# A change to a kernel

A Trainium2 kernel in raw Bass. Each change is traced through the code before it is run; then its result is given, and at the end why.

## The inputs

The reference program's inputs, by name, type and shape:

~~~text
x: float32 [12500, 32]
src: int32 [400000]
dst: int32 [400000]
edge_attr_10: float32 [400000, 10]
edge_attr_3: float32 [400000, 3]
edge_attr_32: float32 [400000, 32]
edge_weight: float32 [400000]
L1_gnn_u: float32 [1, 4]
L1_gnn_m1_g1: float32 [64]
L1_gnn_m1_b1: float32 [64]
L1_gnn_m1_w1: float32 [64, 64]
L1_gnn_m1_c1: float32 [64]
L1_gnn_m1_g2: float32 [64]
L1_gnn_m1_b2: float32 [64]
L1_gnn_m1_w2: float32 [64, 64]
L1_gnn_m1_c2: float32 [64]
L1_gnn_m1_g3: float32 [64]
L1_gnn_m1_b3: float32 [64]
L1_gnn_m1_w3: float32 [64, 64]
L1_gnn_m1_c3: float32 [64]
L1_gnn_m2_g1: float32 [96]
L1_gnn_m2_b1: float32 [96]
L1_gnn_m2_w1: float32 [96, 96]
L1_gnn_m2_c1: float32 [96]
L1_gnn_m2_g2: float32 [96]
L1_gnn_m2_b2: float32 [96]
L1_gnn_m2_w2: float32 [96, 96]
L1_gnn_m2_c2: float32 [96]
L1_gnn_m2_g3: float32 [96]
L1_gnn_m2_b3: float32 [96]
L1_gnn_m2_w3: float32 [96, 32]
L1_gnn_m2_c3: float32 [32]
L2_gnn_w: float32 [4, 32, 32]
L2_gnn_fc_w: float32 [1, 64]
L2_gnn_fc_b: float32 [1]
L2_gnn_bias: float32 [32]
L3_gnn_fc1_w1: float32 [10, 16]
L3_gnn_fc1_w2: float32 [16, 512]
L3_gnn_fc2_w1: float32 [10, 16]
L3_gnn_fc2_w2: float32 [16, 384]
~~~

## The kernel

This version passes the check below. Parts that the changes do not touch are left out, as marked.

~~~python
from contextlib import ExitStack
import numpy as np
import concourse.bass as bass
from concourse import mybir
P = 128
T = 5
SLOTS = 5
N, E, F = 12500, 400000, 32
NB = -(-N // P)
NP = NB * P
GROUPS = E // (P * T)
ITERS = GROUPS // SLOTS
# ... lines 13 to 21 left out
AX = mybir.AxisListType
EPS = 1e-5
SPAN = 16
STRIPS = 3
VT = 294
VR = VT * P
SCAN = VT // STRIPS
LONG = STRIPS * P
assert VR >= NP + E // SPAN and SCAN * STRIPS == VT and SCAN <= P
ONE, FULL = 1, 16
# ... lines 32 to 41 left out
def rep(ap, axis, n):
    a = ap.unsqueeze(axis)
    shape = list(a.shape)
    shape[axis] = n
    return a.broadcast_to(shape)
# ... lines 47 to 78 left out
def half_window_of(nc, eng, m, s, g):
    eng.sem_inc(s["windows"], 1)
# ... lines 81 to 87 left out
    before = further + GROUPS - 1
    dve.wait_ge(s[last], ONE + before + n)
def split_visits_dve(nc, dve, m, s, g, acc, width):
    first, n, further = half_window_of(nc, dve, m, s, g)
    before = further + g
    def add(k, at):
        dve.wait_ge(s["summed"], ONE + before + k + 1)
        dve.wait_ge(s["gained"], ONE + before + k)
        nc.vector.tensor_reduce(m["joined"][:, :], m["ps"][7][:, 0:PIECES * width].rearrange("p (k w) -> p w k", k=PIECES), AX.X, ALU.add
                                ).then_inc(s["added"], 1)
        dve.wait_ge(s["added"], ONE + before + k + 1)
        block = acc[:, bass.ds(at * width, width)]
        nc.vector.tensor_tensor(block, block, m["joined"][:, :], ALU.add).then_inc(s["gained"], 1)
# ... lines 101 to 106 left out
    before = further + g
# ... lines 108 to 141 left out
def stage_windows(nc, m, s):
    with nc.Block() as block:
        @block.vector
        def _(dve):
# ... lines 146 to 155 left out
            dve.wait_ge(s["turned"], ONE + 1)
# ... lines 157 to 190 left out
        def _(pe):
# ... lines 192 to 196 left out
            mm.then_inc(s["turned"], 1)
# ... lines 198 to 212 left out
def turn_keys_pe(nc, m, s, cols):
    for k in range(full_rows(cols)[1]):
# ... lines 215 to 219 left out
        mm.then_inc(s["turned"], 1)
def turn_keys_act(nc, act, m, s, cols):
    whole_tiles, banks = full_rows(cols)
    for k in range(banks):
        act.wait_ge(s["turned"], ONE + k + 1)
# ... lines 225 to 231 left out
        ins.then_inc(s["copied"], 1)
def turn_keys_sp(sp, m, s, cols, to):
    whole_tiles, banks = full_rows(cols)
    sp.wait_ge(s["copied"], ONE + banks)
# ... lines 236 to 272 left out
def stage_setup(nc, m, s):
    with nc.Block() as block:
        @block.sync
        def _(sp):
            sp.dma_start(m["src_int"][:, :], m["src"]).then_inc(s["loaded"], 16)
# ... lines 278 to 300 left out
        def _(dve):
# ... lines 302 to 307 left out
            nc.vector.tensor_scalar(m["before"][:, :], m["ramp"][:, :], m["part"][:, :], None, ALU.is_gt)
# ... lines 309 to 315 left out
            with dve.Fori(0, ITERS) as i:
                for j in range(SLOTS):
# ... lines 318 to 321 left out
                    nc.vector.tensor_tensor(cut(m["hot_high"][j][:, :], t=T), rep(m["high"][:, cols], 2, NB),
                                            rep(m["ramp"][:, 0:NB], 1, T), ALU.is_equal).then_inc(s["hot"], 1)
# ... lines 324 to 330 left out
        def _(pe):
# ... lines 332 to 337 left out
            with pe.Fori(0, ITERS) as i:
                for j in range(SLOTS):
                    pe.wait_ge(s["hot"], ONE + SLOTS * i + j + 1)
                    pe.sem_inc(s["going"], 1)
# ... lines 342 to 357 left out
class Ranks:
# ... lines 359 to 361 left out
    def at(self, i, n):
        return self.per * i + n
# ... lines 364 to 384 left out
    def turn_pe(self, pe, i, n):
# ... lines 386 to 389 left out
        pe.sem_inc(s["going"], 1)
# ... lines 391 to 402 left out
    def look_pe(self, pe, i, n):
# ... lines 404 to 408 left out
        pe.sem_inc(s["going"], 1)
# ... lines 410 to 424 left out
    def place_dve(self, dve, i, n):
        nc, m, s = self.nc, self.m, self.s
        dve.wait_ge(s["rank_picked"], ONE + self.at(i, n) + 1)
        with nc.allow_low_precision(reason="one term of each sum is a whole number below 2 ** 24, the others are zero"):
            nc.vector.tensor_reduce(m["places"][:, self.cols(i, n)], cut(m["picked"][:, :], t=T), AX.X, ALU.add).then_inc(s["rank_placed"], 1)
RANK_SEMS = "rank_hot rank_split rank_low rank_turned rank_looked rank_picked rank_placed"
def stage_convolve(nc, m, s):
    W = F + 1
    x = m["x"][:, :].rearrange("p (b f) -> p b f", f=F)
    ranks = Ranks(nc, m, s, 0, 5, lambda n: m["ps"][RAMP_BANK][:, 0:n])
    def hidden_pe(pe, i, j):
        pe.wait_ge(s["emb_in"][j], 16 * QUARTERS * (i + 1))
        pe.wait_ge(s["bent"], ONE + SLOTS * i + j)
        pe.sem_inc(s["going"], 1)
# ... lines 439 to 449 left out
    with nc.Block() as block:
# ... lines 451 to 515 left out
        def _(pe):
# ... lines 517 to 519 left out
            with pe.Fori(0, ITERS) as i:
                for j in range(SLOTS):
# ... lines 522 to 526 left out
                    pe.wait_ge(s["gathered"][j], 16 * T * (i + 1))
# ... lines 528 to 530 left out
        def _(sp):
# ... lines 532 to 537 left out
            def load(i, j):
                g = SLOTS * i + j
                sp.wait_ge(s["used"][j], ONE + i)
                sp.dma_start(m["index"][j][:, :], m["src"][:, bass.ds(g * T, T)]).then_inc(s["indexed"][j], 16)
# ... lines 542 to 546 left out
            def store(i, j):
# ... lines 548 to 551 left out
                sp.sem_inc(s["going_sp"], 1)
# ... lines 553 to 572 left out
        def _(pool):
            pool.wait_ge(s["stored"], 16)
            with pool.Fori(0, ITERS) as i:
                for j in range(SLOTS):
                    pool.wait_ge(s["indexed"][j], 16 * (i + 1))
                    pool.wait_ge(s["used"][j], ONE + i)
                    pool.sem_inc(s["going"], 1)
                    for t in range(T):
                        nc.gpsimd.indirect_dma_start(
                            out=m["rows"][j][:, t * SPLIT:(t + 1) * SPLIT], out_offset=None, in_=m["split_table"],
                            in_offset=bass.IndirectOffsetOnAxis(ap=m["index"][j][:, t:t + 1], axis=0),
                        ).then_inc(s["gathered"][j], 16)
# ... lines 585 to 638 left out
def stage_edges_first(nc, m, s):
# ... lines 640 to 643 left out
    with nc.Block() as block:
        @block.sync
        def _(sp):
            sp.dma_start(m["x_table"].rearrange("(b p) f -> p b f", p=P), x).then_inc(s["stored"], 16)
            for k, name in enumerate(("m1_w1", "m1_c1", "m1_g1", "m1_b1")):
                sp.dma_start(m["sb_" + name][:, :], m[name]).then_inc(s["weights"], 16)
            def load(i, j):
                g = SLOTS * i + j
                sp.wait_ge(s["turned"][j], ONE + i)
                sp.dma_start(m["index"][j][:, :], m["src"][:, bass.ds(g * T, T)]).then_inc(s["indexed"][j], 16)
# ... lines 654 to 666 left out
        def _(pool):
            pool.wait_ge(s["stored"], 16)
            with pool.Fori(0, ITERS) as i:
                for j in range(SLOTS):
                    pool.wait_ge(s["indexed"][j], 16 * (i + 1))
                    pool.wait_ge(s["turned"][j], ONE + i)
                    pool.sem_inc(s["going"], 1)
                    for t in range(T):
                        nc.gpsimd.indirect_dma_start(
                            out=m["rows"][j][:, t * C2:t * C2 + F], out_offset=None, in_=m["x_table"],
                            in_offset=bass.IndirectOffsetOnAxis(ap=m["index"][j][:, t:t + 1], axis=0),
                        ).then_inc(s["gathered"][j], 16)
        @block.vector
        def _(dve):
# ... lines 681 to 700 left out
            def flip(i, j):
                k = j % 2
                dve.wait_ge(s["turned"][j], ONE + i + 1)
                dve.wait_ge(s["multiplied"], ONE + (SLOTS * i + max(j - 1, 0)))
# ... lines 705 to 726 left out
        def _(act):
            roots_act(nc, act, s, 1, m["bn"][0:C2, 1:2])
            act.wait_ge(s["biased"], ONE + 1)
            with act.Fori(0, ITERS) as i:
                for j in range(SLOTS):
                    g = SLOTS * i + j
                    act.wait_ge(s["multiplied"], ONE + g + 1)
# ... lines 734 to 742 left out
        def _(pe):
# ... lines 744 to 753 left out
            def turn(i, j):
                pe.wait_ge(s["gathered"][j], 16 * T * (i + 1))
                pe.wait_ge(s["attr_in"][j], 16 * (i + 1))
                pe.wait_ge(s["flipped"], ONE + SLOTS * i + j)
                pe.sem_inc(s["going"], 1)
# ... lines 759 to 761 left out
                mm.then_inc(s["turned"][j], 1)
            def multiply(i, j):
# ... lines 764 to 766 left out
                pe.sem_inc(s["going"], 1)
                flipped = m["flipped"][j % 2]
                nc.tensor.matmul(m["ps"][4][0:H, :], m["w"][0:C2, 0:H], flipped[:, 0:512], start=True, stop=True)
                nc.tensor.matmul(m["ps"][5][0:H, 0:P], m["w"][0:C2, 0:H], flipped[:, 512:],
                                 start=True, stop=True).then_inc(s["multiplied"], 1)
# ... lines 772 to 800 left out
def stage_edges_second(nc, m, s):
    W = H + 1
# ... lines 803 to 805 left out
    there = lambda i, j, ahead: not isinstance(i, int) or 0 <= SLOTS * i + j + ahead < GROUPS
    at = lambda i, j, ahead: (i + (j + ahead) // SLOTS, (j + ahead) % SLOTS)
# ... lines 808 to 818 left out
    def products_pe(pe, i, j):
# ... lines 820 to 823 left out
        pe.sem_inc(s["going"], 1)
# ... lines 825 to 974 left out
def stage_nodes(nc, m, s):
    W = H + 1
    SW = SLAB * P
    with nc.Block() as block:
# ... lines 979 to 989 left out
        def _(act):
            roots_act(nc, act, s, 1, m["bn3"][0:H, 1:2])
            with act.Fori(0, SLABS) as i:
                act.wait_ge(s["turned"], ONE + i)
# ... lines 994 to 1017 left out
        def _(dve):
# ... lines 1019 to 1033 left out
            with dve.Fori(0, SLABS) as i:
                dve.wait_ge(s["turned"], ONE + i + 1)
# ... lines 1036 to 1087 left out
        def _(pe):
# ... lines 1089 to 1093 left out
            with pe.Fori(0, SLABS) as i:
                pe.wait_ge(s["slab"], ONE + i + 1)
                pe.wait_ge(s["flipped"], ONE + i)
                pe.sem_inc(s["going"], 1)
# ... lines 1098 to 1101 left out
                mm.then_inc(s["turned"], 1)
                pe.wait_ge(s["flipped"], ONE + i + 1)
                pe.wait_ge(s["agg_out"], ONE + i)
                pe.sem_inc(s["going"], 1)
# ... lines 1106 to 1108 left out
            for layer in range(3):
# ... lines 1110 to 1118 left out
                with pe.Fori(0, NCHUNKS) as c:
                    cols = bass.ds(c * CHUNK, CHUNK)
                    pe.wait_ge(s["lifted"], ONE + layer * NCHUNKS + c)
                    pe.sem_inc(s["going"], 1)
# ... lines 1123 to 1129 left out
            with pe.Fori(0, SLABS) as i:
                pe.wait_ge(s["slab"], ONE + SLABS + i + 1)
                pe.wait_ge(s["added"], ONE + i)
                pe.sem_inc(s["going"], 1)
# ... lines 1134 to 1137 left out
def stage_attention_tables(nc, m, s):
    with nc.Block() as block:
# ... lines 1140 to 1159 left out
        def _(pe):
# ... lines 1161 to 1166 left out
            with pe.Fori(0, SLABS) as i:
                pe.wait_ge(s["slab"], ONE + i + 1)
                pe.wait_ge(s["flipped"], ONE + i)
                pe.sem_inc(s["going"], 1)
# ... lines 1171 to 1173 left out
                mm.then_inc(s["turned"], 1)
                pe.wait_ge(s["flipped"], ONE + i + 1)
                pe.wait_ge(s["logits_out"], ONE + i)
                pe.sem_inc(s["going"], 1)
# ... lines 1178 to 1192 left out
        def _(act):
            with act.Fori(0, SLABS) as i:
                act.wait_ge(s["turned"], ONE + i)
                nc.scalar.copy(m["x_slab"][:, :], m["x"][:, bass.ds(i * SLAB * F, SLAB * F)]).then_inc(s["slab"], 1)
                act.wait_ge(s["turned"], ONE + i + 1)
# ... lines 1198 to 1201 left out
        def _(dve):
# ... lines 1203 to 1246 left out
            turned = m["ps"][4][:, 0:STRIPS * SCAN].rearrange("p (c q) -> p q c", q=SCAN)
            by_strip = lambda a: a[:, :].rearrange("p (q c) -> p q c", c=STRIPS)
            link(nc.vector.tensor_copy(by_strip(m["row_keys"]), turned))
# ... lines 1250 to 1260 left out
def stage_attention_scatter(nc, m, s):
# ... lines 1262 to 1266 left out
    def turned_further_dve(dve, i, j):
        _, n, further = half_window_of(nc, dve, m, s, SLOTS * i + j)
        dve.wait_ge(s["key_in"][j], 16 * (i + 1))
        with dve.If(n > 1):
# ... lines 1271 to 1275 left out
            dve.sem_inc(s["going_dve"], 1)
    def rows_dve(dve, i, j):
# ... lines 1278 to 1281 left out
        for k, (first, last) in enumerate(OF_BANK):
            whole = banks(j, k)[:, 0:(last - first) * OWN].rearrange("p (t k c) -> p t c k", k=PIECES, c=XA)
            ins = nc.vector.tensor_reduce(rows[:, first:last, :], whole, AX.X, ALU.add)
        ins.then_inc(s["joined"], 1)
    def own_pe(pe, i, j):
# ... lines 1287 to 1289 left out
        if not (isinstance(i, int) and g < 2):
            pe.wait_ge(s["joined"], ONE + g - 1)
        pe.sem_inc(s["going"], 1)
# ... lines 1293 to 1296 left out
        with pe.If(n > 1), pe.Fori(1, n) as k:
            w = nc.s_assert_within(first + k, 0, HALF_WINDOWS - 1, skip_runtime_bounds_check_because="visits end in the last window")
            pe.wait_ge(s["more_turned"], ONE + further + k)
            pe.sem_inc(s["going"], 1)
# ... lines 1301 to 1304 left out
    with nc.Block() as block:
        @block.sync
        def _(sp):
            def load(i, j):
                g = SLOTS * i + j
                if not (isinstance(i, int) and g < 3):
                    sp.wait_ge(s["joined"], ONE + g - 1)
                sp.sem_inc(s["going_sp"], 1)
# ... lines 1313 to 1339 left out
        def _(pool):
            with pool.Fori(0, ITERS) as i:
                for j in range(SLOTS):
                    pool.wait_ge(s["joined"], ONE + SLOTS * i + j + 1)
                    pool.wait_ge(s["place_now"][j], ONE + i + 1)
                    pool.sem_inc(s["going_pool"], 1)
                    for t in range(T):
                        nc.gpsimd.indirect_dma_start(
                            out=m["rows_dram"], out_offset=bass.IndirectOffsetOnAxis(ap=m["place_now"][j][:, t:t + 1], axis=0),
                            in_=m["rows"][j][:, t * XA:(t + 1) * XA], in_offset=None,
# ... lines 1350 to 1358 left out
def stage_attention_weigh(nc, m, s):
# ... lines 1360 to 1366 left out
    def weigh(eng, j, first, last):
        v, first, last = first // SPAN, first % SPAN, (last - 1) % SPAN + 1
        return eng.tensor_tensor(m["weighed"][j][:, v * SPAN * HF:(v + 1) * SPAN * HF].rearrange("p (h f e) -> p e h f", h=HEADS, f=F)[:, first:last],
                                 rep(of_tiles(j)[:, v, first:last, 0:F], 2, HEADS), rep(logits(j)[:, v, first:last], 3, F), ALU.mult)
    def tops_dve(dve, i, j):
        n = VSLOTS * i + j
        dve.wait_ge(s["row_in"][j], 16 * (i + 1))
        nc.vector.tensor_reduce(of_heads(m["most"][j][:, :]), of_tiles(j)[:, :, :, F:XA].rearrange("p v e h -> p v h e"), AX.X, ALU.max
                                ).then_inc(s["most"], 1)
        dve.wait_ge(s["own_in"][j], 16 * VG * (i + 1))
        for v in range(VG):
            ins = nc.vector.tensor_tensor(logits(j)[:, v], of_tiles(j)[:, v, :, F:XA], rep(m["own"][j][:, v * HEADS:(v + 1) * HEADS], 1, SPAN), ALU.add)
# ... lines 1379 to 1388 left out
        for v in range(VG):
            ins = nc.vector.tensor_tensor(logits(j)[:, v], logits(j)[:, v], rep(m["tops"][:, bass.ds(n * VH + v * HEADS, HEADS)], 1, SPAN), ALU.subtract)
        ins.then_inc(s["shifted"], 1)
    def sums_dve(dve, i, j):
# ... lines 1393 to 1395 left out
        nc.vector.tensor_reduce(of_heads(now("totals", n)), logits(j).rearrange("p v e h -> p v h e"), AX.X, ALU.add).then_inc(s["totalled"], 1)
# ... lines 1397 to 1399 left out
        nc.vector.tensor_reduce(m["vec"][j][:, :].rearrange("p (v w) -> p v w", v=VG),
                                m["weighed"][j][:, :].rearrange("p (v w e) -> p v w e", v=VG, w=HF), AX.X, ALU.add).then_inc(s["summed"], 1)
    with nc.Block() as block:
# ... lines 1403 to 1411 left out
        def _(pool):
            def owns(i, j):
                pool.wait_ge(s["source_now"][j], ONE + i + 1)
                pool.wait_ge(s["rows_free"][j], ONE + i)
                pool.sem_inc(s["going_pool"], 1)
                for v in range(VG):
                    nc.gpsimd.indirect_dma_start(
                        out=m["own"][j][:, v * HEADS:(v + 1) * HEADS], out_offset=None, in_=m["own_dram"],
                        in_offset=bass.IndirectOffsetOnAxis(ap=m["source_now"][j][:, v:v + 1], axis=0),
                    ).then_inc(s["own_in"][j], 16)
            def part(i, j):
# ... lines 1423 to 1426 left out
            with pool.Fori(0, VITERS - 1) as i:
                for j in range(VSLOTS):
                    part(i, j)
# ... lines 1430 to 1432 left out
            for j in range(VSLOTS):
                part(VITERS - 1, j)
# ... lines 1435 to 1477 left out
def stage_attention_tops(nc, m, s):
# ... lines 1479 to 1481 left out
    def widen(link, most, keys, before, after, same, length):
        d = 1
        while d < length:
            link(nc.vector.tensor_tensor(same[:, d:length], keys[:, d:length], keys[:, 0:length - d], ALU.not_equal))
            link(nc.vector.tensor_scalar(same[:, d:length], same[:, d:length], -BIG, None, ALU.mult))
            apart = rep(same[:, d:length], 1, HEADS) if len(most.shape) == 3 else same[:, d:length]
# ... lines 1488 to 1493 left out
    with nc.Block() as block:
        @block.vector
        def _(dve):
            link = Chain(dve, s["step"])
            dve.wait_ge(s["turned"], ONE + 1)
# ... lines 1499 to 1529 left out
        def _(pe):
# ... lines 1531 to 1533 left out
            mm.then_inc(s["turned"], 1)
# ... lines 1535 to 1553 left out
def stage_attention_unite(nc, m, s):
    W = HF + HEADS
# ... lines 1556 to 1558 left out
    def scale_dve(dve, i, j):
# ... lines 1560 to 1565 left out
        for v in range(VG):
            nc.vector.tensor_scalar(m["hot"][j][:, v * 2 * P:(v + 1) * 2 * P], m["ramp_two"][:, :], m["row_keys"][:, bass.ds(n * VG + v, 1)], None, ALU.is_equal)
            nc.vector.tensor_tensor(rows[:, v, 0:HF].rearrange("p (h f) -> p h f", f=F),
                                    m["vec"][j][:, v * HF:(v + 1) * HF].rearrange("p (h f) -> p h f", f=F), rep(factors[:, v], 2, F), ALU.mult)
        nc.vector.tensor_tensor(rows[:, :, HF:W], now("totals", n).rearrange("p (v h) -> p v h", h=HEADS), factors, ALU.mult
                                ).then_inc(s["scaled"], 1)
    def add_dve(dve, i, j):
        n = VSLOTS * i + j
        dve.wait_ge(s["summed"], ONE + n + 1)
        for v in range(VG):
            dve.sem_inc(s["windows"], 1)
            word = dve.value_load(m["first_row"][0:1, bass.ds(n * VG + v, 1)], min_val=0, max_val=NB - 1)
            b = nc.s_assert_within(word, 0, NB - 1, skip_runtime_bounds_check_because="a block's number")
            blocks = m["acc"][:, bass.ds(b * W, 2 * W)]
            dve.wait_ge(s["added"], ONE + n * VG + v)
            nc.vector.tensor_tensor(blocks, blocks, sums(j, v), ALU.add).then_inc(s["added"], 1)
    def products_pe(pe, i, j):
# ... lines 1583 to 1586 left out
        pe.sem_inc(s["going"], 1)
# ... lines 1588 to 1592 left out
    with nc.Block() as block:
        @block.sync
        def _(sp):
# ... lines 1596 to 1601 left out
            with sp.Fori(1, VITERS) as i:
                for j in range(VSLOTS):
                    sp.wait_ge(s["scaled"], ONE + VSLOTS * (i - 1) + j + 1)
                    sp.sem_inc(s["going_sp"], 1)
# ... lines 1606 to 1610 left out
        def _(dve):
# ... lines 1612 to 1628 left out
            with dve.Fori(0, SLABS) as i:
                dve.wait_ge(s["turned"], ONE + i)
                sums = m["acc"][:, bass.ds(i * SLAB * W, SLAB * W)].rearrange("p (b w) -> p b w", w=W)
                for h in range(HEADS):
                    ins = nc.vector.tensor_tensor(
                        m["slab"][:, :].rearrange("p (b f) -> p b f", b=SLAB)[:, :, h * F:(h + 1) * F],
                        sums[:, :, h * F:(h + 1) * F],
                        rep(m["total"][:, bass.ds(i * SLAB * HEADS, SLAB * HEADS)].rearrange("p (b h) -> p b h", h=HEADS)[:, :, h], 2, F),
# ... lines 1637 to 1643 left out
            link(nc.vector.tensor_tensor(cubed(m["x"]), cubed(m["x"]), rep(m["sb_bias"][:, :], 1, NB), ALU.add))
            layer_norm(nc, dve, link, s, 1, cubed(m["x"]), cubed(m["tmp"]), m["mean"][:, :], m["root"][:, :])
        @block.scalar
        def _(act):
            with act.Fori(0, SLABS) as i:
                act.wait_ge(s["turned"], ONE + i + 1)
# ... lines 1650 to 1654 left out
        def _(pe):
# ... lines 1656 to 1662 left out
            with pe.Fori(0, SLABS) as i:
                pe.wait_ge(s["slab"], ONE + i + 1)
                pe.wait_ge(s["flipped"], ONE + i)
                pe.sem_inc(s["going"], 1)
                for b in range(SLAB):
                    mm = nc.tensor.transpose(m["ps"][b // 4][:, b % 4 * P:(b % 4 + 1) * P], m["slab"][:, b * P:(b + 1) * P], m["ident"][:, :])
                mm.then_inc(s["turned"], 1)
                pe.wait_ge(s["flipped"], ONE + i + 1)
                pe.wait_ge(s["result_out"], ONE + i)
                pe.sem_inc(s["going"], 1)
# ... lines 1673 to 1676 left out
U8, K16 = 8, 16
EMB = 10
SCALE1 = 1.0 / (EMB ** 0.5 * K16 ** 0.5 * (4 * U8) ** 0.5)
SCALE2 = 1.0 / (EMB ** 0.5 * K16 ** 0.5 * (2 * U8) ** 0.5)
# ... lines 1681 to 1696 left out
def stage_directions(nc, m, s):
    with nc.Block() as block:
        @block.sync
        def _(sp):
# ... lines 1701 to 1710 left out
            for dotted in range(2):
                for u in range(U8):
                    rows = m["w_second"][K16 * u:K16 * (u + 1), 4 * U8 * dotted:4 * U8 * (dotted + 1)]
                    for k in range(2):
                        part = m["conv_w2"][:, (1 - k) * P:(2 - k) * P].rearrange("k (o e n) -> k o e n", e=2, n=U8)[:, :, dotted, u]
                        sp.dma_start(rows[:, k * U8:(k + 1) * U8], part, allow_slow_non_contiguous=True).then_inc(s["weights"], 16)
                    part = m["conv_w2"][:, 256 + 64 * dotted:320 + 64 * dotted].rearrange("k (o n) -> k o n", n=U8)[:, :, u]
                    sp.dma_start(rows[:, 2 * U8:3 * U8], part, allow_slow_non_contiguous=True).then_inc(s["weights"], 16)
# ... lines 1719 to 1721 left out
            sp.dma_start(m["x_table"].rearrange("(b p) f -> p b f", p=P), m["tmp"][:, :].rearrange("p (b f) -> p b f", f=F)).then_inc(s["stored"], 16)
# ... lines 1723 to 1726 left out
        def _(dve):
# ... lines 1728 to 1737 left out
            link(nc.vector.tensor_scalar(m["part_at"][:, :], m["starts"][:, :], m["part"][:, :], None, ALU.add))
# ... lines 1739 to 1750 left out
            link(nc.vector.tensor_reduce(m["length"][:, :], m["squared"][:, 0:COLS * 3].rearrange("p (c k) -> p c k", k=3), AX.X, ALU.add))
            reciprocal_root(nc, dve, link, s, 1, m["length"][:, :])
            link(nc.vector.tensor_tensor(dirs, dirs, rep(m["length"][:, :], 2, 3), ALU.mult))
# ... lines 1754 to 1760 left out
            link(nc.vector.tensor_copy(m["unit_int"][:, P:P + 1], m["part"][:, :]))
# ... lines 1762 to 1766 left out
            link(nc.vector.tensor_copy(place, m["part"][:, :]))
# ... lines 1768 to 1774 left out
def stage_tensor_product(nc, m, s):
    W = F
    CHUNKS = 4
    blocks = lambda: m["u"][:, :].rearrange("p (t b w) -> p t b w", t=T, b=4)
    axes = lambda j: m["axes"][j][:, :].rearrange("p (t c) -> p t c", c=3)
# ... lines 1780 to 1789 left out
    def at(i, j, off):
        return i + (j + off) // SLOTS, (j + off) % SLOTS
    def there(i, j, off):
        return not isinstance(i, int) or 0 <= SLOTS * i + j + off < GROUPS
    def hot(g, k):
        return nc.vector.scalar_tensor_tensor(cut(m["onehot_more"][:, :], t=T), rep(m["keys"][:, bass.ds(T * g, T)], 2, P),
                                              m["starts"][:, bass.ds(k, 1)], rep(m["ramp"][:, :], 1, T), ALU.subtract, ALU.is_equal)
    def words_of(eng, g):
        eng.sem_inc(s["windows"], 1)
        word = eng.value_load(m["window"][32:33, bass.ds(g, 1)], min_val=0, max_val=2 ** 30)
        block = lambda v: nc.s_assert_within(v, 0, HALF_WINDOWS - 1, skip_runtime_bounds_check_because="a half window's number")
        visits = lambda v: nc.s_assert_within(v, 0, NB, skip_runtime_bounds_check_because="a group's visits")
        return block(word & 255), visits((word >> 15) & 127), block(word >> 22), visits((word >> 8) & 127)
    def turn_words(eng, i, j):
        g = SLOTS * i + j
        if isinstance(i, int) and not 0 <= g < GROUPS:
            first, n, _ = half_window_of(nc, eng, m, s, g + 2 if g < 0 else g - 3)
            return first, n, first, n
        return words_of(eng, g)
    def sp_group(sp, i, j, again):
        g = SLOTS * i + j
        if again:
            sp.wait_ge(s["copied"][j], ONE + i)
        sp.dma_start(m["index"][j][:, :], m["src"][:, bass.ds(g * T, T)]).then_inc(s["indexed"][j], 16)
        if again or j >= 3:
            sp.wait_ge(s["owned"], ONE + g - 1)
        sp.dma_start(m["hot_turned"][j % 3][:, :], m["turned_dram"][bass.ds(g, 1)].rearrange("g p e -> (g p) e")).then_inc(s["turned_in"][j], 16)
        if again:
            sp.wait_ge(s["gated"], ONE + g - SLOTS + 1)
        sp.dma_start(m["key_row"][j % 3][:, :], key_row_of(m, g, "dst_rows")).then_inc(s["key_in"][j], 16)
        sp.dma_start(m["axes"][j][:, :], m["dirs_dram"][:, bass.ds(g * 3 * T, 3 * T)]).then_inc(s["axes_in"][j], 16)
        sp.dma_start(m["strength"][j][:, :], m["edge_weight"][:, bass.ds(g * T, T)]).then_inc(s["axes_in"][j], 16)
        if again:
            sp.wait_ge(s["doubled"], ONE + CHUNKS * (g - SLOTS + 1))
        for k, name in enumerate(("h1", "h2")):
            sp.dma_start(m[name][j][:, :],
                         m["hidden_dram"][bass.ds(g, 1), K16 * k:K16 * (k + 1), :].rearrange("g h e -> (g h) e").unsqueeze(0).broadcast_to([U8, K16, T * P])
                         ).then_inc(s["hidden_in"][j], 16)
        if again:
# ... lines 1829 to 1834 stand in the diff
        rows = m["rows_x"][j][:, :].rearrange("p (t b w) -> p t b w", t=T, b=4)
        nc.scalar.copy(blocks()[:, :, :, K16:K16 + U8], rows).then_inc(s["copied"][j], 1)
    def act_hot(act, i, j):
        g = SLOTS * i + j
        act.wait_ge(s["hot_in"][j], 16 * (i + 1))
        if not (isinstance(i, int) and g < 2):
            act.wait_ge(s["first_summed"], ONE + g - 1)
        nc.scalar.copy(m["onehot"][j % 3][:, :], m["hot_half"][j][:, :]).then_inc(s["hot_whole"], 1)
    def act_flip(act, i, j, half):
        act.wait_ge(s["turned"], ONE + 2 * (SLOTS * i + j) + half + 1)
# ... lines 1845 to 1854 left out
    def act_turn(act, i, j):
# ... lines 1856 to 1864 left out
            act_tanh(act, *at(i, j, -2))
        if there(i, j, 1):
            act_flip(act, *at(i, j, 1), 1)
        if there(i, j, 0):
            act_units(act, i, j, 1)
        if there(i, j, -1):
# ... lines 1871 to 1890 stand in the diff
            dve.wait_ge(s["hidden_in"][j], 32 * (i + 1))
        for pair in range(2):
            dve.wait_ge(s["brackets"], ONE + CHUNKS * (SLOTS * i + j) + 2 * half + pair + 1)
            nc.vector.tensor_tensor(m["first"][2 * half + pair][:, :].rearrange("p (k e) -> p k e", k=2), bank_pair(4 + 2 * pair, width),
                                    rep(m["h1"][j][:, columns(half)], 1, 2), ALU.mult).then_inc(s["weighted"], 1)
    def dve_second(dve, i, j, half):
        width = HALVES[half][1]
        for pair in range(2):
            dve.wait_ge(s["spread"], ONE + CHUNKS * (SLOTS * i + j) + 2 * half + pair + 1)
            nc.vector.tensor_tensor(m["second"][pair][:, :].rearrange("p (k e) -> p k e", k=2)[:, :, columns(half)],
                                    bank_pair(4 + 2 * pair, width), rep(m["h2"][j][:, columns(half)], 1, 2),
                                    ALU.mult).then_inc(s["doubled"], 1)
    def dve_totals(dve, i, j):
        g = SLOTS * i + j
        r, out = axes(j), returned()
# ... lines 1906 to 1909 left out
        dve.wait_ge(s["prepared"], ONE + (min(g + 4, GROUPS) if isinstance(i, int) else g + 4))
        nc.vector.tensor_tensor(along, out[:, :, 1:4, 0:K16], rep(r, 3, K16), ALU.mult).then_inc(s["along"], 1)
        nc.vector.tensor_tensor(vectors, rep(out[:, :, 0, K16:K16 + U8], 2, 3), rep(r, 3, U8), ALU.mult).then_inc(s["vector_parts"], 1)
        dve.wait_ge(s["along"], ONE + g + 1)
        nc.vector.tensor_reduce(summed, along.rearrange("p t c w -> p t w c"), AX.X, ALU.add).then_inc(s["totalled"], 1)
        dve.wait_ge(s["vector_parts"], ONE + g + 1)
        nc.vector.tensor_tensor(vectors, vectors, out[:, :, 1:4, K16:K16 + U8], ALU.add).then_inc(s["vectored"], 1)
        dve.wait_ge(s["totalled"], ONE + g + 1)
        nc.vector.tensor_tensor(cut(m["unbounded"][:, :], t=T), summed, out[:, :, 0, 0:K16], ALU.add).then_inc(s["summed_up"], 1)
    def dve_bound(dve, i, j):
# ... lines 1920 to 1922 left out
        nc.vector.tensor_tensor(rows[:, :, 0:K16], cut(m["bounded"][:, :], t=T), rep(m["strength"][j][:, :], 2, K16),
                                ALU.mult).then_inc(s["gated"], 1)
    def dve_rows(dve, i, j):
# ... lines 1926 to 1929 left out
        nc.vector.tensor_tensor(rows[:, :, K16:ST].rearrange("p t (w c) -> p t c w", c=3),
                                m["vectors"][:, :].rearrange("p (t c w) -> p t c w", t=T, c=3),
                                rep(rows[:, :, 0:U8], 2, 3), ALU.mult).then_inc(s["edge_rows"], 1)
    def dve_turned_further(dve, i, j, n):
        def turned(k):
            return nc.vector.tensor_scalar(m["turned_more"][:, :], m["key_row"][j % 3][:, :], m["part_at"][:, k], None, ALU.is_equal)
        with dve.If(n > 1):
            _, visits, further = half_window_of(nc, dve, m, s, SLOTS * i + j)
            dve.wait_ge(s["key_in"][j], 16 * (i + 1))
            turned(slice(1, 2)).then_inc(s["more_turned"], 1)
            with dve.If(visits > 2), dve.Fori(2, visits) as k:
                dve.wait_ge(s["more_owned"], ONE + further + k - 1)
                turned(bass.ds(k, 1)).then_inc(s["more_turned"], 1)
            dve.wait_ge(s["more_owned"], ONE + further + visits - 1)
            dve.sem_inc(s["going_dve"], 1)
# ... lines 1945 to 1957 left out
        add = dve_add
# ... lines 1959 to 1967 left out
    def dve_turn(dve, i, j):
# ... lines 1969 to 1972 left out
        if there(i, j, 1):
            dve_front(dve, *at(i, j, 1))
# ... lines 1975 to 1982 left out
        if there(i, j, -3):
            dve_further_visits(dve, *at(i, j, -3), n)
        if there(i, j, -2):
            dve_bound(dve, *at(i, j, -2))
            dve_rows(dve, *at(i, j, -2))
        if there(i, j, 0):
# ... lines 1989 to 1994 stand in the diff
        for chunk in range(CHUNKS):
            if chunk % 2 == 0 and not (isinstance(i, int) and g == 0):
                pe.wait_ge(s["doubled"], ONE + CHUNKS * (g - 1) + 2 * half + chunk // 2 + 1)
            rows = slice(32 * ((chunk - 1) % 4), 32 * ((chunk - 1) % 4) + 32)
            mm = nc.tensor.matmul(m["ps"][4 + chunk][:, 0:HALVES[half][1]], m["w_tensor"][rows, chunk * P:(chunk + 1) * P],
                                  m["u_turned"][j % 3][rows, columns(half)], start=True, stop=True)
# ... lines 2001 to 2040 left out
    def pe_turn_inputs(pe, i, j, half):
        g = SLOTS * i + j
        pe.wait_ge(s["prepared"], ONE + g + 1)
# ... lines 2044 to 2047 left out
        mm.then_inc(s["turned"], 1)
# ... lines 2049 to 2066 left out
    def pe_further_visits(pe, i, j, n):
        with pe.If(n > 1):
# ... lines 2069 to 2072 left out
            pe.sem_inc(s["going"], 1)
# ... lines 2074 to 2077 left out
    def pe_own(pe, i, j, first):
# ... lines 2079 to 2083 left out
        pe.sem_inc(s["going"], 1)
# ... lines 2085 to 2088 left out
    def pe_own_further(pe, i, j, n):
        g = SLOTS * i + j
        of_block = lambda b: m["x_pieces"][:, bass.ds(b * OWN, OWN)]
        with pe.If(n > 1):
            begin, visits, further = half_window_of(nc, pe, m, s, g)
            with pe.Fori(1, visits) as k:
                b = nc.s_assert_within(begin + k, 0, HALF_WINDOWS - 1, skip_runtime_bounds_check_because="visits end in the last window")
                pe.wait_ge(s["more_turned"], ONE + further + k)
                pe.sem_inc(s["going"], 1)
# ... lines 2098 to 2127 left out
            pe_brackets(pe, *at(i, j, 1), 0)
        if there(i, j, -2):
            pe_first_visit(pe, *at(i, j, -2))
        if there(i, j, 2):
            pe_own_further(pe, *at(i, j, 2), n_ahead)
    with nc.Block() as block:
        @block.sync
        def _(sp):
            for j in range(SLOTS):
                sp_group(sp, 0, j, False)
            with sp.Fori(1, ITERS) as i:
                for j in range(SLOTS):
                    sp_group(sp, i, j, True)
            sp.wait_ge(s["all_added"], ONE + 1)
            sp.dma_start(m["tmp"][HALF_P:P, :], m["acc"][0:HALF_P, NB * W:HALF_WINDOWS * W]).then_inc(s["halves_in"], 16)
            sp.dma_start(m["tmp"][0:HALF_P, W:NB * W], m["acc"][HALF_P:P, NB * W:(HALF_WINDOWS - 1) * W]).then_inc(s["halves_in"], 16)
            sp.wait_ge(s["finished"], ONE + 1)
            sp.dma_start(m["out"], m["x"][:, :]).then_inc(s["stored"], 16)
# ... lines 2146 to 2161 stand in the diff
            act_turn(act, -1, SLOTS - 1)
            for j in range(SLOTS):
                act_turn(act, 0, j)
            with act.Fori(0, (ITERS - 2) // ROUNDS) as r:
                for i in rounds_of(r):
                    for j in range(SLOTS):
# ... lines 2168 to 2170 left out
            for j in range(3):
                act_turn(act, ITERS, j)
            roots_act(nc, act, s, 1, m["root"][:, :])
        @block.vector
        def _(dve):
            nc.vector.memset(m["acc"][:, :], 0.0).then_inc(s["added_up"], 1)
# ... lines 2177 to 2182 stand in the diff
            with dve.Fori(0, (ITERS - 2) // ROUNDS) as r:
                for i in rounds_of(r):
                    for j in range(SLOTS):
                        dve_turn(dve, i, j)
            for j in range(SLOTS):
                dve_turn(dve, ITERS - 1, j)
# ... lines 2189 to 2217 left out
def build(nc, d):
    with ExitStack() as ctx:
        m = dict(d)
        m["hidden_dram"] = nc.dram_tensor("hidden_dram", (GROUPS, 2 * K16, T * P), F32, kind="Internal").ap()
# ... lines 2222 to 2240 left out
        def sems(stage, plain, slotted=""):
# ... lines 2242 to 2245 left out
            def sem(name, slot=""):
# ... lines 2247 to 2251 left out
                elif name not in FROM_ZERO:
                    nc.sync.sem_inc(taken[-1], ONE)
# ... lines 2254 to 2265 left out
        sb("part", 1); sb("scrap", 64, I32, parts=1); sb("ramp", P); sb("starts", NB); sb("ident", P); sb("before", P); sb("ones", P); sb("attr_sum", 2 * F)
# ... lines 2267 to 2275 left out
        with ExitStack() as scope:
# ... lines 2277 to 2298 left out
            with ExitStack() as turns:
                hot_tiles(turns, BF16)
                with ExitStack() as inner:
# ... lines 2302 to 2304 left out
                    stage_windows(nc, m, sems("window", "loaded step extremes turned counted prefixed tabled stored"))
                with ExitStack() as inner:
# ... lines 2307 to 2309 left out
                    stage_keys(nc, m, sems("keys", "loaded step keyed worded stored turned copied key_out"))
                with ExitStack() as inner:
                    m["rows"] = [inner.enter_context(nc.sbuf_tensor(f"rows{j}", [P, T * SPLIT], BF16)) for j in range(SLOTS)]
                    m["index"] = [inner.enter_context(nc.sbuf_tensor(f"index{j}", [P, T], I32)) for j in range(SLOTS)]
# ... lines 2314 to 2318 left out
                    sb("w_hidden", 2 * K16, into=inner); sb("x_split", NB * SPLIT, BF16, into=inner); sb("joined", WIDE, into=inner)
                    rank_tiles(inner, RANKED[0])
                    stage_convolve(nc, m, sems("conv", RANK_SEMS + " to_root rooted going going_sp step cleared scaled gained stored windows first_hot more_hot summed added all_added halves_in "
                                               "weights_in scaled_hidden bent", "gathered indexed used emb_in hidden hidden_out key_in hot_turned hot_out turned_out src_row_in"))
            with ExitStack() as inner:
# ... lines 2324 to 2326 left out
                slots("rows", T * C2); slots("index", T, I32); slots("a1", T * P, parts=H)
# ... lines 2328 to 2332 left out
                stage_edges_first(nc, m, sems("first", RANK_SEMS + " step to_root rooted going stored weights node_sums totals rowed columns folded shifted biased multiplied flipped lifted a1_made counted", "gathered indexed turned attr_in a1_out src_row_in"))
            ranking.close()
            with ExitStack() as inner:
                slots("rows", T * H); slots("pieces", T * PIECES * (H + 1), BF16); slots("a1", T * P, parts=H + 1)
                sb("square_acc", T * H, into=inner); sb("lift2", T * H, into=inner); sb("rest", T * H, into=inner); sb("joined", H + 1, into=inner)
# ... lines 2338 to 2342 left out
        with ExitStack() as inner:
# ... lines 2344 to 2358 left out
            stage_nodes(nc, m, sems("nodes", "step to_root rooted going weights cleared turned slab product bent lifted biased turned_back summed totals folded w3_made w3_out flipped agged agg_out measured shifted added unmarked marked numbered scattered"))
# ... lines 2360 to 2364 left out
        with ExitStack() as scope:
            sb("row_pieces", HALF_WINDOWS * PIECES * XA, BF16, into=scope); sb("part_at", NB, into=scope)
            with ExitStack() as inner:
# ... lines 2368 to 2372 left out
                stage_attention_tables(nc, m, sems(
                    "tables", "weights stored step vectors_made vectors_out slab flipped going turned logits logits_out own_done marked halves_in "
                    "last_made last_turned carried carry_turned keyed keys_turned"))
            with ExitStack() as inner:
# ... lines 2377 to 2381 left out
                stage_attention_scatter(nc, m, sems("att_scatter", "going going_sp going_dve going_pool windows owned joined more_owned more_turned",
                                                    "turned_in key_in place_now scattered"))
        with ExitStack() as inner:
# ... lines 2385 to 2387 left out
            stage_attention_weigh(nc, m, sems("att_weigh", "going_pool most sums owned bent topped shifted exped weighed pool_weighed totalled summed",
                                              "row_in own_in source_now rows_free vec_out"))
        with ExitStack() as inner:
# ... lines 2391 to 2395 left out
            stage_attention_tops(nc, m, sems("att_tops", "step turned edged edges_turned rowed edges_back fallen turned_back made"))
        with ExitStack() as inner:
            W = HF + HEADS
# ... lines 2399 to 2402 left out
            stage_attention_unite(nc, m, sems("att_unite", "to_root rooted weights step going going_sp slab turned flipped result result_out windows numbered scaled summed added",
                                              "vec_in"))
        attention.close()
        with ExitStack() as scope:
# ... lines 2407 to 2416 left out
            with ExitStack() as inner:
                for name, cols, dt in (("index", T, I32), ("axes", T * 3, F32), ("strength", T, F32), ("h1", T * P, F32), ("h2", T * P, F32), ("rows_x", T * F, F32),
# ... lines 2419 to 2425 left out
                for name, cols in (("u", T * P), ("outputs", T * P), ("dots", T * 48), ("summed", T * K16),
                                   ("unbounded", T * K16), ("bounded", T * K16), ("vectors", T * 24)):
                    sb(name, cols, into=inner)
                m["along"] = m["dots"]
                sb("acc", HALF_WINDOWS * F, into=inner)
                stage_tensor_product(nc, m, sems(
                    "tp", "hot_whole halves_in all_added going_sp going_dve joined owned more_owned more_turned step to_root rooted finished stored added_up going going_pool multiplied prepared turned flipped brackets weighted "
                    "unit_sums units_out spread doubled contracted outputs_out returned along vector_parts totalled vectored summed_up bounded gated edge_rows "
                    "windows first_summed first_added more_hot summed added", "gathered indexed axes_in hidden_in copied key_in hot_in turned_in"))
# ... lines 2435 to 2437 left out
def laid_out(x, src, dst, edge_attr_10, edge_attr_3, edge_attr_32, edge_weight, **w):
# ... lines 2439 to 2445 left out
    out = dict(
        x_in=np.ascontiguousarray(x_in.reshape(NB, P, F).transpose(1, 0, 2).reshape(P, -1)),
        src=by_group(src), dst=by_group(dst), pairs=by_group(np.stack([src, dst], 1)),
        src_rows=np.ascontiguousarray(np.asarray(src).reshape(GROUPS, P, T).transpose(0, 2, 1).reshape(GROUPS, -1)),
# ... lines 2450 to 2464 left out
    t1 = np.asarray(w["L3_gnn_fc1_w2"]).reshape(K16, 4, 2 * U8, U8).transpose(1, 2, 3, 0)
    big = np.zeros((P, 4, U8, K16), np.float32)
# ... lines 2467 to 2471 left out
    t2 = np.asarray(w["L3_gnn_fc2_w2"]).reshape(K16, 6, U8, U8).transpose(0, 1, 3, 2)
    out["conv_w2"] = np.ascontiguousarray(np.concatenate(
        [np.concatenate([t2[:, 0], t2[:, 1]], 2).reshape(K16, -1), np.concatenate([t2[:, 2], t2[:, 3]], 2).reshape(K16, -1),
         t2[:, 4].reshape(K16, -1), t2[:, 5].reshape(K16, -1)], 1))
    out["conv_hidden"] = np.ascontiguousarray(np.concatenate([w["L3_gnn_fc1_w1"], w["L3_gnn_fc2_w1"]], 1))
    return {k: np.ascontiguousarray(v) for k, v in out.items()}
_INTERNAL = dict(sorted_pairs=((E, 2), I32), x_table=((NP, F), F32), window_dram=((GROUPS, 1), I32),
# ... lines 2479 to 2493 left out
~~~

## The check

Each version is built for the chip and then run in the instruction-level simulator with its race detector on. The run must end, and the outputs must be finite and agree with the reference within bounds. A version can fail by a data race, a semaphore race, a deadlock, NaN or inf, wrong values, a read of memory that it has not written, or a refusal by the build. The simulator fills memory that was never written with NaN and refuses most reads of bytes that still belong to an earlier tile. The race detector takes semaphore waits and drains, with what follows from them, as order. Queue order serves between TensorE's matmuls and transposes, except in the row-tile case below; on another engine it does not order a compute instruction's write after an earlier compute instruction's read, whatever the distance. It also counts as data races, when nothing orders them, two engines on one PSUM bank and 32-partition quadrant, reads included; two matmuls from different row tiles of one tiling mode into one bank and quadrant; and two Pool instructions in which different Q7 cores both read or both write the same 16 partitions, the cores being counted from each operand's start partition. A wait on an engine's compute instruction covers its earlier compute instructions. Most reads of SBUF or PSUM bytes last written under another tensor's name are refused, padding included.

## Change 1, to the kernel above

~~~diff
--- before.py
+++ after.py
@@ -1829,6 +1829,28 @@
             sp.wait_ge(s["hot_whole"], ONE + g - SLOTS + 1)
             sp.sem_inc(s["going_sp"], 1)
         sp.dma_start(m["hot_half"][j][:, :], m["hot_dram"][bass.ds(g, 1)].rearrange("g p e -> (g p) e")).then_inc(s["hot_in"][j], 16)
+    def pool_gather(pool, i, j):
+        pool.wait_ge(s["indexed"][j], 16 * (i + 1))
+        pool.wait_ge(s["copied"][j], ONE + i)
+        pool.sem_inc(s["going_pool"], 1)
+        for t in range(T):
+            nc.gpsimd.indirect_dma_start(
+                out=m["rows_x"][j][:, t * F:(t + 1) * F], out_offset=None, in_=m["x_table"],
+                in_offset=bass.IndirectOffsetOnAxis(ap=m["index"][j][:, t:t + 1], axis=0),
+            ).then_inc(s["gathered"][j], 16)
+    def pool_prepare(pool, i, j):
+        g = SLOTS * i + j
+        u, r = blocks(), axes(j)
+        part = m["dots"][:, :].rearrange("p (t c w) -> p t c w", t=T, c=3)
+        pool.wait_ge(s["copied"][j], ONE + i + 1)
+        pool.wait_ge(s["axes_in"][j], 32 * (i + 1))
+        pool.wait_ge(s["joined"], ONE + g + 1)
+        nc.gpsimd.tensor_tensor(part, u[:, :, 0:3, K16:2 * K16], rep(r, 3, K16), ALU.mult).then_inc(s["multiplied"], 1)
+        nc.gpsimd.tensor_tensor(u[:, :, 0:3, 0:K16], rep(u[:, :, 3, K16:2 * K16], 2, 3), rep(r, 3, K16), ALU.mult).then_inc(s["multiplied"], 1)
+    def pool_turn(pool, i, j):
+        if there(i, j, 3):
+            pool_gather(pool, *at(i, j, 3))
+        pool_prepare(pool, i, j)
     def act_inputs(act, i, j):
         act.wait_ge(s["gathered"][j], 16 * T * (i + 1))
         act.wait_ge(s["turned"], ONE + 2 * (SLOTS * i + j))
@@ -1871,20 +1893,16 @@
             act_hot(act, *at(i, j, -1))
         if there(i, j, 2):
             act_inputs(act, *at(i, j, 2))
-    def dve_front(dve, i, j):
-        g = SLOTS * i + j
-        u, r = blocks(), axes(j)
-        part = m["dots"][:, :].rearrange("p (t c w) -> p t c w", t=T, c=3)
-        dve.wait_ge(s["copied"][j], ONE + i + 1)
+    def dve_join(dve, i, j):
+        g = SLOTS * i + j
         dve.wait_ge(s["owned"], ONE + g + 1)
+        dve.wait_ge(s["turned"], ONE + 2 * g)
         nc.vector.tensor_reduce(m["u"][:, :].rearrange("p (b w) -> p b w", w=F)[:, :, K16 + U8:F],
                                 m["ps"][0][:, 0:T * OWN].rearrange("p (b k w) -> p b w k", k=PIECES, w=U8), AX.X, ALU.add).then_inc(s["joined"], 1)
-        dve.wait_ge(s["joined"], ONE + g + 1)
-        dve.wait_ge(s["axes_in"][j], 32 * (i + 1))
-        nc.vector.tensor_tensor(part, u[:, :, 0:3, K16:2 * K16], rep(r, 3, K16), ALU.mult).then_inc(s["multiplied"], 1)
-        nc.vector.tensor_tensor(u[:, :, 0:3, 0:K16], rep(u[:, :, 3, K16:2 * K16], 2, 3), rep(r, 3, K16), ALU.mult)
-        dve.wait_ge(s["multiplied"], ONE + g + 1)
-        nc.vector.tensor_reduce(u[:, :, 3, 0:K16], part.rearrange("p t c w -> p t w c"), AX.X, ALU.add).then_inc(s["prepared"], 1)
+    def dve_front(dve, i, j):
+        g = SLOTS * i + j
+        dve.wait_ge(s["multiplied"], ONE + 2 * (g + 1))
+        nc.vector.tensor_reduce(blocks()[:, :, 3, 0:K16], m["dots"][:, :].rearrange("p (t c w) -> p t w c", t=T, c=3), AX.X, ALU.add).then_inc(s["prepared"], 1)
     def dve_first(dve, i, j, half):
         width = HALVES[half][1]
         if half == 0:
@@ -1989,6 +2007,7 @@
             dve_second(dve, i, j, 0)
         if there(i, j, 2):
             dve_turned_further(dve, *at(i, j, 2), n_ahead)
+            dve_join(dve, *at(i, j, 2))
     def pe_brackets(pe, i, j, half):
         g = SLOTS * i + j
         pe.wait_ge(s["flipped"], ONE + 2 * g + half + 1)
@@ -2146,16 +2165,15 @@
             sp.wait_ge(s["stored"], 16)
         @block.gpsimd
         def _(pool):
-            with pool.Fori(0, ITERS) as i:
+            for j in range(3):
+                pool_gather(pool, 0, j)
+            for j in range(SLOTS):
+                pool_turn(pool, 0, j)
+            with pool.Fori(1, ITERS - 1) as i:
                 for j in range(SLOTS):
-                    pool.wait_ge(s["indexed"][j], 16 * (i + 1))
-                    pool.wait_ge(s["copied"][j], ONE + i)
-                    pool.sem_inc(s["going_pool"], 1)
-                    for t in range(T):
-                        nc.gpsimd.indirect_dma_start(
-                            out=m["rows_x"][j][:, t * F:(t + 1) * F], out_offset=None, in_=m["x_table"],
-                            in_offset=bass.IndirectOffsetOnAxis(ap=m["index"][j][:, t:t + 1], axis=0),
-                        ).then_inc(s["gathered"][j], 16)
+                    pool_turn(pool, i, j)
+            for j in range(SLOTS):
+                pool_turn(pool, ITERS - 1, j)
         @block.scalar
         def _(act):
             act_inputs(act, 0, 0)
@@ -2177,6 +2195,7 @@
             dve.wait_ge(s["added_up"], ONE + 1)
             _, n, _ = half_window_of(nc, dve, m, s, 0)
             dve_turned_further(dve, 0, 0, n)
+            dve_join(dve, 0, 0)
             dve_turn(dve, -1, SLOTS - 1)
             for j in range(SLOTS):
                 dve_turn(dve, 0, j)
~~~

### Trace

1. The diff, hunk by hunk.
 - Hunk 1 adds `pool_gather`, `pool_prepare` and `pool_turn`. Buffers: `index`, `rows_x`, `u`, `axes`, `dots`. Semaphores: `indexed`, `copied`, `going_pool`, `gathered`, `axes_in`, `joined`, `multiplied`.
 - Hunk 2 splits the old `dve_front` into `dve_join` (PSUM bank 0 into `u` columns 24:32, new wait on `turned`) and a short `dve_front` (reduce `dots` into `u`, `prepared`). `multiplied` now rises twice per group.
 - Hunk 3 calls `dve_join` at offset 2 at the end of `dve_turn`.
 - Hunk 4 replaces the Pool loop of gathers: three gathers first, then `pool_turn` for all groups.
 - Hunk 5 adds `dve_join(dve, 0, 0)` to the Vector prologue.

2. Names and operands. `sems("tp", ...)` lists `going_pool`, `multiplied`, `joined` and `turned`, and `copied`, `axes_in` are slotted. The two Pool operations are `tensor_tensor` over SBUF tiles `u`, `dots` and `axes`; the Trainium skill bars the Pool engine from PSUM, and bank 0 is still read by Vector. All operands start at partition 0, so core k serves the same 16 partitions in each. No new allocation is made. Closed.

3. Counts of `multiplied`. Both Pool operations increment, so after group g the value is ONE + 2(g+1), and `dve.wait_ge(s["multiplied"], ONE + 2 * (g + 1))` asks exactly that. Group 0: ONE+2; group 3: ONE+8; last group 624 (GROUPS = 400000/640 = 625): ONE+1250. Closed.

4. Does `u`, a single buffer, get overwritten while TensorE still transposes group g-1? ScalarE's `act_inputs` waits `turned` ONE+2g, and `dve_join` waits the same number, which is both halves of g-1. Pool waits on `copied[j]` and `joined`, so its write to `u[:, :, 0:3, 0:K16]` follows those waits. Its first operation reads columns 16:32 of blocks 0:3, its second writes 0:16 of them, which are disjoint. The second reads block 3 columns 16:32, written by the ScalarE copy and the join. Closed by these waits.

5. `m["along"] = m["dots"]`: can Pool write `dots` for a group while Vector uses it as `along`? `dve_totals` of g waits `prepared` ONE+g+4, so it fits turn g+2 or later, where front(g+3) has run. Say it stands in turn t for group t-2. Pool's write for t+2 waits `joined` of t+2, which is issued at the end of turn t, after front(t+1) and after those totals. A wait on an engine's compute instruction covers its earlier compute instructions. The call to `dve_totals` is on an omitted line; with it in turn t the order holds. No race is shown.

6. Does the join at offset 2 stall Vector? In turn t it waits `owned` of t+2 and `turned` of t+1. `dve_turned_further` for t+2, just before it, already waits on TensorE's further visits for t+2. ScalarE's turn t flips half 1 of t+1 and then runs `act_inputs` for t+2 with the same `turned` number, so both transposes belong to turn t, and their `prepared` of t+1 comes from front(t+1) earlier in Vector's turn t. No cycle appears from that wait.

7. Pool's order. In `pool_turn` for group g the gather of g+3 comes first, then the prepare of g. Before, gathers stood alone on Pool and nothing on Vector waited for Pool to get past a gather of a later group. Question: can gather(g+3) need something that Vector gives only after prepare(g)?
 - gather(g+3) waits `indexed[j]`, incremented by the `index` load in SP's `sp_group` for g+3.
 - SP issues that load only after passing every wait of `sp_group` for g+2, since waits and DMA starts are executed in program order by that sequencer.
 - With `again`, group h waits `sp.wait_ge(s["gated"], ONE + g - SLOTS + 1)`, which needs group h-5 gated. For h = g+2 that is group g-3.
 - `gated` rises in `dve_bound`, called as `dve_bound(dve, *at(i, j, -2))`, so group g-3 is gated in Vector's turn g-1.
 - In that same turn `dve_front(dve, *at(i, j, 1))` is front(g), and it stands before the call of `dve_bound`. front(g) waits for prepare(g).

8. Real numbers, first occurrence.
 - Pool prologue: gathers 0, 1, 2. Pool turns 0 and 1 gather groups 3 and 4; their indices are loaded with `again` False, and no `gated` wait applies.
 - Pool turn 2: gather 5, slot 0, needs `indexed[0]` ≥ 32. SP's group 5 (i=1, j=0) issues its index load after `copied[0]` ≥ ONE+1, before its `gated` wait. This passes, and prepare(2) can follow.
 - SP's group 5 continues: `owned` ≥ ONE+4, then `gated` ≥ ONE+5-5+1 = ONE+1, so `dve_bound` of group 0.
 - Pool turn 3: `at(0, 3, 3)` = (1, 1), group 6. Its gather waits `indexed[1]` ≥ 32. The only first-iteration load gave 16; the second is in SP's group 6, behind SP's `gated` wait in group 5.
 - Vector turn 2 runs `dve_front` of `at(0, 2, 1)` = group 3, waiting `multiplied` ≥ ONE+8. Pool has done prepare for 0, 1 and 2, so it stands at ONE+6. The `dve_bound` of `at(0, 2, -2)` = group 0 is below that wait.
 - So Vector waits for Pool's prepare(3), Pool for SP's index load of group 6, SP for Vector's `gated` of group 0.

9. Can something break the circle? Turns 0 and 1 give `dve_bound` offsets -2 and -1, which `there` rejects, so group 0 cannot be gated before turn 2. `gated` starts at ONE at most and group 0's bound is its first increment, so ONE+1 is not met earlier. SP's loop has no other index load of slot 1 in between. Pool is in order: its wait for `indexed[1]` precedes prepare(3) on the same queue. Nothing printed gives another route; the omitted lines of `dve_turn` (1969 to 1972 and 1975 to 1982) do not move the printed call of `dve_front` below that of `dve_bound`. The circle stays closed on every schedule.

10. Remaining places. Reuse of `axes[j]`: the SP load for group h waits `gated` of h-5, which lies on Vector after its front and so after Pool's read. Reuse of `rows_x[j]`: the gather waits `copied[j]` ONE+i. The end bounds: `there(i, j, 3)` with integer i stops gathers at 624, and the runtime loop of 1 to ITERS-2 reaches at most group 622. These close.

11. Weighing. The memory orders and counts examined hold; no race is seen among the few groups that run before the stop. The three-party wait of step 8 does not depend on timing and is met at group 3 of this stage. The forecast is that the run stops in the tensor-product stage with Vector, Pool and SP waiting on each other.

Verdict before the run: it deadlocks (chance of passing: 3 in 100).

### Result

The version deadlocked.

~~~text
DeadlockException: Deadlock detected!
simulate(): machine quiescent with 15 timeline(s) still parked — deadlock:
  Core 0: DVE waits for PL, PL waits for SP, SP waits for DVE.
  The program has branches, so an instruction said to be still to come may never run.
  Core 0: DVE is stuck at I-13492 (TensorReduce, kernel.py:1905): tp_multipli
~~~

## Trying a fix

Step 8 found this circle, which the message confirms: DVE waits for PL, PL for SP, SP for DVE, with DVE stuck at kernel.py:1905 on a name cut at `tp_multipli`. A repair must let Pool reach prepare(3) before gather(6); swapping the calls in `pool_turn` does so and keeps every wait.

~~~diff
--- before.py
+++ after.py
@@ -1849,7 +1849,7 @@
         nc.gpsimd.tensor_tensor(u[:, :, 0:3, 0:K16], rep(u[:, :, 3, K16:2 * K16], 2, 3), rep(r, 3, K16), ALU.mult).then_inc(s["multiplied"], 1)
     def pool_turn(pool, i, j):
+        pool_prepare(pool, i, j)
         if there(i, j, 3):
             pool_gather(pool, *at(i, j, 3))
-        pool_prepare(pool, i, j)
     def act_inputs(act, i, j):
         act.wait_ge(s["gathered"][j], 16 * T * (i + 1))
~~~

Prepare(3) now follows gather(5), whose index load SP issues before its `gated` wait. Vector can finish front(3) and bound group 0, which lets SP load index 6. In general gather(g+3) needs `gated` of g-3 from turn g-1, while prepare(g+1) is first needed in turn g. Counts are unchanged. The remaining risk is a race or stall behind the early stop, through left-out waits around `along` or the join, but the printed order closes them. Chance of passing: 82 in 100.

The patched version passed the check.

The run confirms that swapping the two calls in `pool_turn` cures the fault; the patched version was not run on a chip. In exchange, gather(g+3) now stands behind prepare(g) and its `joined` wait. The try's "must" is too strong: the circle could also be opened in `sp_group`, if the index load went ahead of the waits of the group before it that need the held Vector work. The forecast's "the printed order closes them" guesses: the call of `dve_totals` is on a left-out line.

## Why change 1 failed

The deciding rule comes from the code: each queue stops at an unmet wait, so whatever stands behind it is held too. Before the change Pool's queue held gathers only, and `dve_front` made its products on Vector, so front(g) needed no index load of a later group. The Trainium skill's page on debugging hangs names unsatisfiable semaphore waits as a cause of hangs, so a chip would hang too (not run).

The trace in hindsight. The forecast before the first run was right. Steps 7 and 8 decided it, and their numbers recount correctly: 5-5+1 = 1, 2·4 = 8 and 2·3 = 6.

Step 6 is false where it says `dve_turned_further` "already waits on TensorE's further visits": that wait is under `with dve.If(n > 1)`, so with one visit it is skipped. The finding does not use it.

Step 5 rests on the omitted call of `dve_totals`, and step 6 on the omitted placing of the transposes. The patched version keeps the join at offset 2, the Pool products and `along` sharing `dots`, and passes, so the simulator reports no race or cycle there.

To carry over. When compute is put on a queue behind a prefetch for a later group, follow the prefetch's feeder through every earlier wait on its own queue, and check that none needs a result of the compute now standing behind the prefetch.
